# A change to a kernel

A Trainium2 kernel in raw Bass. Each change is traced through the code before it is run; then its result is given, and at the end why.

## The inputs

From the reference program:

~~~python
kernel_name = 'mk_early_fusion_d2_tok_img1024_r4_dbd7f9'
~~~

The reference program's inputs, by name, type and shape:

~~~text
x: float32 [16, 96, 96, 3]
txt: float32 [16, 77, 256]
L0_tok_W_proj: float32 [256, 768]
L0_tok_b_proj: float32 [256]
L0_tok_pos_emb: float32 [36, 256]
L0_attn_qkv_w: float32 [256, 768]
L0_attn_qkv_b: float32 [768]
L0_attn_out_w: float32 [256, 256]
L0_attn_out_b: float32 [256]
L0_ffn_up: float32 [8, 512, 256]
L0_ffn_gate: float32 [8, 512, 256]
L0_ffn_down: float32 [8, 256, 512]
L0_ffn_router: float32 [8, 256]
L0_ffn_w_up_s: float32 [512, 256]
L0_ffn_w_gate_s: float32 [512, 256]
L0_ffn_w_down_s: float32 [256, 512]
L1_attn_in_proj_w: float32 [512, 256]
L1_attn_in_proj_b: float32 [512]
L1_attn_conv_w: float32 [256, 1, 4]
L1_attn_conv_b: float32 [256]
L1_attn_x_proj_w: float32 [96, 256]
L1_attn_x_proj_b: float32 [96]
L1_attn_dt_proj_w: float32 [256, 64]
L1_attn_dt_proj_b: float32 [256]
L1_attn_A_log: float32 [1, 16]
L1_attn_D_param: float32 [256]
L1_attn_out_proj_w: float32 [256, 256]
L1_attn_out_proj_b: float32 [256]
L1_attn_skip_proj_w: float32 [256, 256]
L1_attn_skip_proj_b: float32 [256]
L1_ffn_clip_x: float32 [1]
L1_ffn_clip_down: float32 [1]
L1_ffn_w_gate: float32 [704, 256]
L1_ffn_w_up: float32 [704, 256]
L1_ffn_w_down: float32 [256, 704]
~~~

## The kernel

This version passes the check below. Parts that the changes do not touch are left out, as marked.

~~~python
from contextlib import ExitStack
import numpy as np
import concourse.bass as bass
from concourse import mybir
F32 = mybir.dt.float32
BF16 = mybir.dt.bfloat16
I32 = mybir.dt.int32
ALU = mybir.AluOpType
ACT = mybir.ActivationFunctionType
AX = mybir.AxisListType
P = 128
B, IMG, TXT, D = 16, 36, 77, 256
S = IMG + TXT
SROWS = S // 16 * 16
ATTN_LOADS = 9
T = B * S
KT = D // P
PATCH = 768
PK = PATCH // P
HEADS, HD = 16, 16
QUADS = HEADS // 4
# ... lines 22 to 35 left out
FFN, FT, FP = 704, 6, 128
FLAST = FFN - (FT - 1) * FP
QMAX = 127.0
ROUND = 1.5 * 2.0 ** 23
S4 = S + S % 2
AT_CONV, AT_SILU, AT_RANK, AT_RANK_OUT, AT_DT, AT_SOFTPLUS, AT_STEPS = 0, 1, 2, 3, 4, 4, 5
AT_GATE, AT_OUT, AT_RESID = 1, 1, 2
AT_NORMALISE, AT_TURN, AT_IN, AT_PAD = 4, 5, 6, 7
OPENING = 1
AT_SKIP = (3, 4)
FILL = (19, 2, 4)
FIRST_SEQS, OTHER_SEQS = slice(0, GB), slice(GB, B)
BUT_ONE_SEQS, ONE_SEQ = slice(0, B - 1), slice(B - 1, B)
ROUTER_BANKS = (0, 1, 3, 4)
TAIL_SEQS = 4
# ... lines 51 to 56 stand in the diff
C_ID, C_MQ, C_UP = 0, 128, 128 + S
C_REP = C_UP + S
C_E8 = C_REP + 32
C_K128 = C_E8 + EXPERTS
NK128 = (T + ETILE - 1) // ETILE
C_TILE = C_K128 + NK128
C_RES = C_TILE + ETILES
C_RES8 = C_RES + EXPERTS * B
C_TOKEN = C_RES8 + EXPERTS
C_NOBODY = C_TOKEN + B
NCONST = C_NOBODY + 1
class Seq:
    def __init__(self, eng, sem, base=0):
        self.eng, self.sem, self.base, self.n = eng, sem, base, 0
# ... lines 71 to 74 left out
        self.eng.wait_ge(self.sem, self.base + self.n)
    def step(self, instruction):
        self.done(instruction)
        self.wait()
def build(nc, a, out):
    ctx = ExitStack()
    with ctx:
        def sb(name, shape, dt=F32):
            return ctx.enter_context(nc.sbuf_tensor(name, shape, dt))
        def sem(name):
            return ctx.enter_context(nc.semaphore(name))
        ps = ctx.enter_context(nc.psum_tensor("ps", [P, 8, 512], F32))
# ... lines 87 to 93 stand in the diff
        round_at = sb("round_at", [P, 2])
        stats = sb("stats", [S, B, 6])
        lnt = sb("lnt", [S, 6, B])
        mean = sb("mean", [S, B])
        rstd = sb("rstd", [S, B])
        shift = sb("shift", [S, B])
        arena = sb("arena", [P, EXPERTS * EW])
        work = sb("work", [P, WORK])
        ident = const[:, C_ID:C_ID + P]
        def psb(bank):
            return ps[:, bank, :].bitcast(BF16)
        def decay_ps(n):
            return ps[:, 4 + n, 0:KT * N].rearrange("p (q s) -> p q s", s=S)
        def view(store, at, shape, parts=P):
            n = int(np.prod(shape))
            v = store[0:parts, at:at + n]
            if len(shape) > 1:
                names = "abcd"[:len(shape)]
                v = v.rearrange(f"p ({' '.join(names)}) -> p {' '.join(names)}", **{k: s for k, s in zip(names[1:], shape[1:])})
            return v
        class Place:
            def __init__(self, store, at=0):
                self.store, self.at = store, at
            def take(self, shape, parts=P):
                v = view(self.store, self.at, shape, parts)
# ... lines 119 to 136 left out
        xT = pl.take((KT, S))
# ... lines 138 to 140 left out
        probs = pl.take((QUADS, 4, S), S)
        probsT = pl.take((QUADS, 4, S), S)
        attn = pl.take((QUADS, S))
        rsum = pl.take((HEADS, 1), S)
        attn_n = pl.take((D,), S)
        attn_nT = pl.take((KT, S))
        assert pl.at <= WORK - D - 1
        zero = view(work, WORK - D - 1, (D + 1,))
        sh_w = sb("sh_w", [P, EW])
        xn2_all = sb("xn2", [P, B, D + 1])
        xn2_named = xn2_all[0:S]
        xn2 = xn2_named[:, :, 0:D]
# ... lines 153 to 158 stand in the diff
        rtop = pl.take((B, 1), S)
        rpick = pl.take((B, EXPERTS), S)
        chosen = pl.take((B, EXPERTS), S)
        prefix = pl.take((B, EXPERTS), S)
        total = pl.take((EXPERTS, B), S)
        summed = pl.take((EXPERTS, B), S)
        etiles = pl.take((EXPERTS, NK128), S)
        ecount = pl.take((EXPERTS,), S)
        esum = pl.take((EXPERTS,), S)
        ebase = pl.take((EXPERTS,), S)
        tile_ge = pl.take((ETILES, EXPERTS), S)
        tile_e = pl.take((ETILES,), S)
        slotf = pl.take((B,), S)
        s_gate = pl.take((2, 4 * S))
        raw_d = view(work, pl.at, (KT, FFN))
        s_hT = pl.take((HT, 4 * S))
        chosenb = sb("chosenb", [S, B, EXPERTS], BF16)
        upperb = sb("upperb", [S, S], BF16)
        onesb = sb("onesb", [S, S], BF16)
        slot = sb("slot", [S, B], I32)
        tile_expert = sb("tile_expert", [1, ETILES], I32)
# ... lines 180 to 187 left out
        slot_token = sb("slot_token", [P, ETILES], I32)
        apart = sb("apart", [P, ETILES])
        slots_in = nc.dram_tensor("slots_in", (SLOTS, D + 1), F32).ap()
        answers_e = nc.dram_tensor("answers_e", (T + SLOTS, D), F32).ap()
# ... lines 192 to 208 left out
        pl = Place(xT2_flat)
# ... lines 210 to 233 left out
        guq = sb("guq", [P, KT, 2 * FT * FP], BF16)
        gq, uq = guq[:, :, 0:FT * FP], guq[:, :, FT * FP:2 * FT * FP]
        dq = sb("dq", [FP, FT, D], BF16)
        wscale = sb("wscale", [P, 3, FT])
        winv = sb("winv", [P, 2 * FT])
        clips = sb("clips", [P, 2])
        clip_sig = sb("clip_sig", [P, 2])
        raw_gu = xn2_all[0:FP, :, 0:D]
        pl = Place(arena)
        hid = pl.take((FT, T), FP)
# ... lines 244 to 247 left out
        amax1 = pl.take((4,), 1)
        xscale = pl.take((2,))
        hscale = pl.take((2,))
        gscale = pl.take((FT,), FP)
        uscale = pl.take((FT,), FP)
        dscale = pl.take((D,))
        dcol = pl.take((KT,))
        diag_d = pl.take((KT, P))
        answer_f = [pl.take((D,), S) for _ in range(2)]
        xqf = [pl.take((4, D), S) for _ in range(2)]
        xqb = [pl.take((4 * D // 2,), S).bitcast(BF16).rearrange("p (b d) -> p b d", b=4) for _ in range(2)]
        xqT = pl.take((KT * T // 2,)).bitcast(BF16).rearrange("p (k t) -> p k t", k=KT)
# ... lines 260 to 266 stand in the diff
        qk_ps, qk_ready, v_ps, v_ready = sem("qk_ps"), sem("qk_ready"), sem("v_ps"), sem("v_ready")
        score_ps, negmax_ready = sem("score_ps"), sem("negmax_ready")
        probsT_ps, probs_ready, av_ps = sem("probsT_ps"), sem("probs_ready"), sem("av_ps")
        attn_copied, attnT_ps, rsum_ready, attn_ready = sem("attn_copied"), sem("attnT_ps"), sem("rsum_ready"), sem("attn_ready")
        attn_nT_ps, attn_nT_ready = sem("attn_nT_ps"), sem("attn_nT_ready")
        oproj_ps, resid1_ready, bias_added = sem("oproj_ps"), sem("resid1_ready"), sem("bias_added")
        kz_ready, turned_dve, turned_act = sem("kz_ready"), sem("turned_dve"), sem("turned_act")
        out_done, token_kept = sem("out_done"), sem("token_kept")
        moe_in, experts_in, slots_zeroed = sem("moe_in"), sem("experts_in"), sem("slots_zeroed")
        xn2_ready, xn2T_ps, xT2_ready = sem("xn2_ready"), sem("xn2T_ps"), sem("xT2_ready")
        logits_ps, route, chosen_ready, counts_ps, slots_ready = (sem("logits_ps"), sem("route"), sem("chosen_ready"),
                                                                 sem("counts_ps"), sem("slots_ready"))
# ... lines 279 to 311 left out
        def _(sp):
            for part in range(PK // 2):
                k = slice(2 * part, 2 * part + 2)
                sp.dma_start(tok_w[:, k, :], a["tok_w"][:, k, :]).then_inc(patch_in[part], 16)
                sp.dma_start(patches[:, k, :], a["patches"][:, k, :]).then_inc(patch_in[part], 16)
            sp.dma_start(tok_bias, a["tok_b"]).then_inc(tok_in, 16)
            sp.dma_start(pos, a["pos"]).then_inc(tok_in, 16)
            sp.dma_start(const[:, :], a["const"]).then_inc(const_in, 16)
            sp.dma_start(resid[IMG:S, :, :], a["txt"].rearrange("b s d -> s b d")).then_inc(txt_in, 16)
            for dst, name in ((qk_w, "qk_w"), (qk_b, "qk_b"), (v_w, "v_w"), (o_w, "o_w"), (head_mask, "head_mask")):
                sp.dma_start(dst, a[name]).then_inc(attn_in, 16)
            for dst, name in ((v_b, "v_b"), (o_b, "o_b")):
                sp.dma_start(dst[0:SROWS], a[name].broadcast_to([SROWS, D])).then_inc(attn_in, 16)
                sp.dma_start(dst[SROWS:S], a[name]).then_inc(attn_in, 16)
            for c, name in enumerate(("clip_x", "clip_h")):
                sp.dma_start(clips[:, c:c + 1], a[name].broadcast_to([P, 1])).then_inc(clip_in, 16)
# ... lines 328 to 334 stand in the diff
            for e in range(EXPERTS):
                sp.dma_start(arena[:, e * EW:(e + 1) * EW], a["ex_w"][e]).then_inc(experts_in, 16)
            sp.wait_ge(scattered, 16 * B)
            def load_tile(j, par, first):
                if not first:
                    sp.wait_ge(xgT_ps, j - 1)
                    sp.wait_ge(token_kept, 3 * j - 3)
                sp.dma_start(xg_named[par], slots_in[bass.ds(j * ETILE, ETILE), :]).then_inc(xg_in[par], 16)
            load_tile(0, 0, True)
            load_tile(1, 1, True)
            for n, name in enumerate(("f_gate", "f_up")):
                sp.dma_start(raw_gu[:, n * FT:(n + 1) * FT, :], a[name]).then_inc(ffn_in, 16)
            sp.wait_ge(sdown_ps, 8)
            for dst, name in ((in_w, "in_w"), (in_b, "in_b"), (conv_w, "conv_w"), (conv_b, "conv_b"), (rank_w, "rank_w"),
                              (rank_b, "rank_b"), (bc_w, "bc_w"), (bc_b, "bc_b"), (dt_w, "dt_w"), (dt_b, "dt_b"),
                              (d_par, "d_par"), (out_w, "out_w"), (skip_w, "skip_w"), (outskip_b, "outskip_b")):
                sp.dma_start(dst, a[name]).then_inc(ssm_in, 16)
            sp.dma_start(raw_d, a["f_down"]).then_inc(ffn_d_in, 16)
            sp.dma_start(a_neg, a["a_log"].broadcast_to([P, STATES])).then_inc(ssm_in, 16)
            with sp.Fori(0, (ETILES - 2) // 2) as i:
# ... lines 355 to 357 left out
            sp.wait_ge(wq_ready, 2 * FT)
            for par in range(2):
                sp.wait_ge(ey_out[par], 16 * (ETILES // 2))
            for n in range(B // 4):
                theirs = answers_e[4 * n * S:4 * (n + 1) * S].rearrange("(b s) d -> s b d", s=S)
                for rows in (slice(0, SROWS), slice(SROWS, S)):
                    sp.dma_start(xn2[rows, 4 * n:4 * n + 4, :], theirs[rows]).then_inc(gathered[n], 16)
            for g in range(GROUPS):
                par = g % 2
                sp.wait_ge(proj_ready, 4 * g + 2)
                sp.dma_start(c_rows[par], bc[STATES:2 * STATES, :]).then_inc(c_out, 16)
                sp.wait_ge(c_out, 16 * (g + 1))
                if g >= 2:
                    sp.wait_ge(read_ready, CHUNKS * (g - 1) + 2)
                sp.dma_start(c_all[par], c_rows[par].unsqueeze(0).broadcast_to([P, STATES, N])).then_inc(c_in[par], 16)
            for n in range(B // 2):
                sp.wait_ge(final_ready, 2 * n + 2)
                for rows in (slice(0, SROWS), slice(SROWS, S)):
                    sp.dma_start(out[2 * n:2 * n + 2, rows].rearrange("b s d -> s b d"), resid[rows, 2 * n:2 * n + 2, :]).then_inc(out_done, 16)
            sp.wait_ge(out_done, 16 * B)
        def pool_attention(pool):
            def spread_keys(b):
                pool.wait_ge(qk_ready, b + 1)
                pool.tensor_tensor(kz, qkT[:, KT:2 * KT, :].unsqueeze(2).broadcast_to([P, KT, 2, S]),
                                   head_mask.unsqueeze(1).unsqueeze(3).broadcast_to([P, KT, 2, S]), ALU.mult).then_inc(kz_ready, 1)
# ... lines 383 to 388 left out
            pool.wait_ge(pool_set, 7)
# ... lines 390 to 402 left out
        def pool_ssm(pool):
            def split(g, par):
                pool.wait_ge(proj_ready, 4 * g + 4)
                mid, low = slice(32, 64), slice(64, 96)
# ... lines 407 to 411 left out
            def step(g, par, c_loads, more=True):
                for c in range(CHUNKS):
                    k = g * CHUNKS + c
                    kp = c % 2
                    if more and c == 5:
# ... lines 417 to 423 left out
                    pool.tensor_tensor(read[kp], state[kp], c_all[par][:, 2 * c:2 * c + 2, :].unsqueeze(2).broadcast_to([P, 2, KT, N]), ALU.mult)\
# ... lines 425 to 435 left out
            step(GROUPS - 1, 1, 16 * (GROUPS // 2), more=False)
        @block.gpsimd
        def _(pool):
            pool.memset(zero[:, 0:D], 0.0).then_inc(pool_set, 1)
            pool.memset(onesf[:, :], 1.0).then_inc(pool_set, 1)
            pool.memset(round_at[:, 0:1], ROUND).then_inc(pool_set, 1)
            pool.memset(round_at[:, 1:2], -ROUND).then_inc(pool_set, 1)
            pool.memset(ones2[:, :], 1.0).then_inc(pool_set, 1)
            for half in vh:
                pool.memset(half, 1.0).then_inc(pool_set, 1)
# ... lines 446 to 451 left out
            def keep_tokens(j):
                pool.wait_ge(xg_in[j % 2], 16 * (j // 2) + 16)
                named = xg_named[j % 2][:, D:D + 1]
                pool.tensor_scalar(apart[:, j:j + 1], named, float(T), float(P * j), ALU.is_ge, ALU.mult).then_inc(token_kept, 1)
# ... lines 456 to 465 left out
                    .then_inc(ey_out[j % 2], 16)
                if j + 2 < ETILES:
                    keep_tokens(j + 2)
            pool.memset(xpad, 0.0).then_inc(pads_zero, 1)
            pool_ssm(pool)
            pool_ffn(pool)
        def act_rstd(act, turn, seqs=slice(0, B), load=True):
            if load:
                act.preload_act_table_set("natural_log_exp_and_others")
            act.wait_ge(dve_ln, LN_OPS * turn + LN_VAR)
            act.activation(lnt[:, 3, seqs], lnt[:, 2, seqs], ACT.Ln).then_inc(act_ln, 1)
# ... lines 477 to 485 stand in the diff
                    h = 4 * r + j
                    last = act.activation(probs[:, r, j], ps[0:S, 3 + r, j * S:(j + 1) * S], ACT.Exp, bias=negmax[:, h:h + 1])
                last.then_inc(probs_ready, 1)
            def turn_probs(b, r):
                act.wait_ge(probsT_ps, QUADS * b + r + 1)
                act.activation(probsT[:, r], ps[0:S, 3 + r, 0:4 * S].rearrange("p (j s) -> p j s", j=4), ACT.Copy).then_inc(turned_act, 1)
            def outputs(b):
                act.wait_ge(av_ps, b + 1)
                act.activation(attn, ps[:, 7, 0:QUADS * S].rearrange("p (r s) -> p r s", r=QUADS), ACT.Copy).then_inc(attn_copied, 1)
            def turn_back(b):
                act.wait_ge(attn_nT_ps, b + 1)
                act.activation(attn_nT, ps[:, 2, 0:KT * S].rearrange("p (k s) -> p k s", k=KT), ACT.Copy).then_inc(attn_nT_ready, 1)
# ... lines 498 to 505 stand in the diff
                    exps(b, r)
                for r in (2, 3):
                    turn_probs(b, r)
# ... lines 509 to 515 stand in the diff
            step(B - 1, more=False)
# ... lines 517 to 522 stand in the diff
                act.activation(resid[0:IMG, 2 * pair:2 * pair + 2, :],
                               ps[0:IMG, 4 + pair % 4, :].rearrange("p (b d) -> p b d", b=2), ACT.Copy).then_inc(img_ready, 1)
        def act_router(act):
            for b in range(B):
                if b == B - 1:
                    act_rstd(act, 2, ONE_SEQ, load=False)
                act.wait_ge(xn2T_ps, b + 1)
                act.activation(xT2[:, :, b * S:(b + 1) * S], ps[:, ROUTER_BANKS[b % 4], 0:KT * S].rearrange("p (k s) -> p k s", k=KT), ACT.Copy).then_inc(xT2_ready, 1)
        def act_shared(act):
            with act.Fori(0, (4 * HT) // 2) as i:
                n = 2 * i
                for par in range(2):
# ... lines 535 to 537 left out
        def act_experts(act):
            def turn(j, par):
                act.wait_ge(xgT_ps, j + 1)
                act.activation(xgT[par], ps[:, 0, 0:KT * ETILE].rearrange("p (k s) -> p k s", k=KT), ACT.Copy).then_inc(xgT_ready, 1)
# ... lines 542 to 544 left out
            def hidden(j):
                act.wait_ge(ehT_ps, j + 1)
                act.activation(e_hT, ps[:, 5, :].rearrange("p (m s) -> p m s", m=HT), ACT.Copy).then_inc(ehT_ready, 1)
            for j, bank in enumerate(FIRST_TURNS):
                act.wait_ge(xgT_ps, j + 1)
                act.activation(xgT[j], ps[:, bank, 0:KT * ETILE].rearrange("p (k s) -> p k s", k=KT), ACT.Copy).then_inc(xgT_ready, 1)
# ... lines 551 to 570 left out
        def act_weights(act, w):
            act.wait_ge(wqT_ps, w + 1)
            act.activation(guq[:, :, bass.ds(w * FP, FP)], psb(7)[:, 0:KT * FP].rearrange("p (k i) -> p k i", k=KT), ACT.Copy).then_inc(wqT_ready, 1)
        def act_weights_down(act):
            for n in range(FT // 2):
                act.wait_ge(wqT_ps, 2 * FT + n + 1)
                for m in range(2 * n, 2 * n + 2):
                    rows = slice(0, FP if m < FT - 1 else FLAST)
                    last = act.activation(dq[rows, m, :], ps[rows, 1 + n, m % 2 * D:(m % 2 + 1) * D], ACT.Copy)
                last.then_inc(wqT_ready, 1)
        def act_ffn(act):
# ... lines 582 to 587 left out
            def turn_x(g):
                for k in range(KT):
                    act.wait_ge(xqT_ps, KT * g + k + 1)
                    act.activation(xqT[:, k, g * 4 * S:(g + 1) * 4 * S].rearrange("p (b s) -> p b s", b=4),
                                   psb(2 * (g % 2) + k)[:, 0:4 * S4].rearrange("p (b s) -> p b s", b=4)[:, :, 0:S], ACT.Copy).then_inc(xqT_ready, 1)
            round_x(0)
            round_x(1)
            for g in range(FG):
                if g + 2 < FG:
                    round_x(g + 2)
                turn_x(g)
            act.wait_ge(fscale_ready, 2)
            act.sem_inc(fup_ready, 2)
            for i in range(FG * FT):
# ... lines 602 to 605 left out
                if i % 2 == 1:
                    act.wait_ge(fup_ps, i + 1)
                    act.activation(f_up[i // 2 % 2], ps[0:FP, 2 * pair + 1, 0:4 * S], ACT.Copy, scale=uscale[:, m:m + 1]).then_inc(fup_ready, 1)
# ... lines 609 to 613 left out
            for piece in range(B // 2):
                if piece + 1 < B // 2:
                    round_hid(piece + 1)
                if piece % 2 == 1:
                    act.wait_ge(hclip, piece + 1)
                    cols = slice(2 * piece * S, (2 * piece + 2) * S)
                    act.activation(hq[:, :, cols], hid[:, :, cols], ACT.Identity, bias=round_at[0:FP, 1:2]).then_inc(hq_odd, 1)
        def act_ssm(act):
            def turn(g, par):
                act.wait_ge(x3T_ps, g + 1)
                act.activation(x3T[par], ps[:, 0, 0:KT * N].rearrange("p (k s) -> p k s", k=KT), ACT.Copy).then_inc(x3T_ready, 1)
# ... lines 625 to 650 left out
            def projections(g, par, first=False):
# ... lines 652 to 655 left out
                for dst, rows in ((bc, 96), (bc_hi, 96), (bc3[par], 32)):
                    act.activation(dst[0:rows, :], ps[0:rows, 0, N:2 * N], ACT.Identity, bias=bc_b[0:rows, :]).then_inc(proj_ready, 1)
# ... lines 658 to 676 left out
            def step(g, par, more=True, before=True, turn_next=True):
                for c in range(CHUNKS):
                    if c < CHUNKS - 1:
                        decays(g, c + 1, par)
                    elif more:
# ... lines 682 to 684 left out
                    if more:
# ... lines 686 to 705 left out
            projections(0, 0, first=True)
            softplus(0)
            turn(1, 1)
            act.wait_ge(aneg_done, 2)
            decays(0, 0, 0, first=True)
            act.wait_ge(shift_ready, 1)
            step(0, 0, before=False)
            with act.Fori(0, (GROUPS - 4) // 2) as i:
                for half in range(2):
                    step(2 * i + 1 + half, 1 - half)
            step(GROUPS - 3, 1)
            step(GROUPS - 2, 0, turn_next=False)
# ... lines 718 to 723 stand in the diff
            act.activation(clip_sig[:, :], clips[:, :], ACT.Exp, scale=-1.0).then_inc(clip_exp, 1)
            act_attention(act)
            act_router(act)
            act_shared(act)
            act_experts(act)
            act_weights_down(act)
            act_rstd(act, 3, FIRST_SEQS)
            act_ssm(act)
            act_rstd(act, 6, LAST_SEQS, load=False)
            act_ffn(act)
        def dve_layernorm(dve, turn, seqs=slice(0, B)):
# ... lines 735 to 741 left out
            q.done(dve.tensor_scalar(lnt[:, 2, seqs], lnt[:, 2, seqs], 1.0 / D, EPS, ALU.mult, ALU.add))
            q.step(dve.tensor_tensor(lnt[:, 1, seqs], lnt[:, 1, seqs], lnt[:, 1, seqs], ALU.mult))
            q.step(dve.scalar_tensor_tensor(out=lnt[:, 2, seqs], in0=lnt[:, 1, seqs], scalar=0.25, in1=lnt[:, 2, seqs], op0=ALU.mult, op1=ALU.add))
            assert q.n == LN_VAR
            dve.wait_ge(act_ln, 2 * turn + 2)
            y, v, t = lnt[:, 3, seqs], lnt[:, 2, seqs], lnt[:, 4, seqs]
            q.step(dve.tensor_tensor(t, y, y, ALU.mult))
            q.step(dve.tensor_tensor(t, t, v, ALU.mult))
            q.step(dve.tensor_scalar(t, t, -0.5, 1.5, ALU.mult, ALU.add))
            q.step(dve.tensor_tensor(rstd[:, seqs], y, t, ALU.mult))
            assert q.n == LN_OPS
# ... lines 753 to 759 stand in the diff
            for m in range(KT):
# ... lines 761 to 767 stand in the diff
                    h = B // 2 * IMG
                    dve.tensor_tensor(tokT[:, m, c * h:(c + 1) * h].rearrange("p (b n) -> p b n", n=IMG),
                                      ps[:, 2 * m + c, 0:h].rearrange("p (b n) -> p b n", n=IMG),
                                      pos[:, m, :].unsqueeze(1).broadcast_to([P, B // 2, IMG]), ALU.add).then_inc(tokT_ready, 1)
            dve.wait_ge(txt_in, 16)
            for b in range(B):
                dve.wait_ge(img_ready, b // 2 + 1)
                dve.bn_stats(stats[:, b, :], resid[:, b, :]).then_inc(stats_done, 1)
            dve.wait_ge(stats_done, B)
        def dve_attention(dve):
            def normalise(b, first=False):
# ... lines 779 to 784 stand in the diff
                                  qk_b.unsqueeze(2).broadcast_to([P, 2 * KT, S]), ALU.add).then_inc(qk_ready, 1)
            def values(b, par):
                dve.wait_ge(v_ps, b + 1)
                dve.tensor_tensor(vh[par][:, :, 0:HD], ps[0:S, 0, 0:D].rearrange("p (h e) -> p h e", h=HEADS),
                                  v_b.rearrange("p (h e) -> p h e", h=HEADS), ALU.add).then_inc(v_ready, 1)
            def maxima(b):
                for r in range(QUADS):
                    dve.wait_ge(score_ps, QUADS * b + r + 1)
                    dve.tensor_reduce(negmax[:, 4 * r:4 * r + 4].unsqueeze(2), ps[0:S, 3 + r, 0:4 * S].rearrange("p (j s) -> p j s", j=4),
                                      AX.X, ALU.max, negate=True).then_inc(negmax_ready, 1)
            def turn_probs(b, r):
                dve.wait_ge(probsT_ps, QUADS * b + r + 1)
                dve.tensor_copy(probsT[:, r], ps[0:S, 3 + r, 0:4 * S].rearrange("p (j s) -> p j s", j=4)).then_inc(turned_dve, 1)
            def weigh(b):
                dve.wait_ge(attnT_ps, b + 1)
                heads = ps[0:S, 2, :].rearrange("p (h e) -> p h e", h=HEADS)
                dve.reciprocal(rsum, heads[:, :, HD:HD + 1]).then_inc(rsum_ready, 1)
                dve.wait_ge(rsum_ready, b + 1)
                dve.tensor_tensor(attn_n.rearrange("p (h e) -> p h e", h=HEADS), heads[:, :, 0:HD],
                                  rsum.broadcast_to([S, HEADS, HD]), ALU.mult).then_inc(attn_ready, 1)
            def add_resid(b):
                dve.wait_ge(oproj_ps, b + 1)
                dve.wait_ge(bias_added, b + 1)
                dve.tensor_tensor(resid[:, b, :], ps[0:S, 2, 0:D], resid[:, b, :], ALU.add).then_inc(resid1_ready, 1)
                dve.wait_ge(resid1_ready, b + 1)
                dve.bn_stats(stats[:, b, :], resid[:, b, :]).then_inc(stats_done, 1)
            def step(b, par, first=False, last=False, answer=True):
# ... lines 812 to 817 stand in the diff
                if not last:
                    queries_keys(b + 1)
                turn_probs(b, 1)
                if not first:
                    weigh(b - 1)
                if not last:
# ... lines 824 to 829 stand in the diff
            step(1, 1, answer=False)
            with dve.Fori(0, (B - 4) // 2) as i:
                for half in range(2):
                    step(2 * i + 2 + half, half)
            step(B - 2, 0)
            step(B - 1, 1, last=True)
            add_resid(B - 2)
            dve.wait_ge(stats_done, B + B - 1)
            dve_layernorm(dve, 1, BUT_ONE_SEQS)
            for b in range(TAIL_SEQS):
                dve_xn2(dve, b)
            weigh(B - 1)
# ... lines 842 to 849 left out
        def dve_router(dve):
# ... lines 851 to 857 left out
            q.step(dve.tensor_tensor(rpick, logits, rtop.broadcast_to([S, B, EXPERTS]), ALU.is_equal))
            e8 = const[0:S, C_E8:C_E8 + EXPERTS].unsqueeze(1).broadcast_to([S, B, EXPERTS])
            q.step(dve.tensor_tensor(rpick, rpick, e8, ALU.mult))
            q.step(dve.tensor_reduce(rtop, rpick, AX.X, ALU.min))
            q.step(dve.tensor_tensor(chosen, rtop.broadcast_to([S, B, EXPERTS]), e8, ALU.is_equal))
            assert q.n == CHOICE_OPS
            dve.tensor_copy(chosenb[:, :, :], chosen).then_inc(chosen_ready, 1)
        def dve_slots(dve):
# ... lines 866 to 869 left out
            q.step(dve.tensor_tensor_scan(summed.rearrange("p e b -> p (e b)"), const[0:S, C_RES:C_RES + EXPERTS * B],
                                          total.rearrange("p e b -> p (e b)"), 0.0, ALU.mult, ALU.add))
            q.step(dve.tensor_tensor(etiles, summed[:, :, B - 1:B].broadcast_to([S, EXPERTS, NK128]),
                                     const[0:S, C_K128:C_K128 + NK128].unsqueeze(1).broadcast_to([S, EXPERTS, NK128]), ALU.is_gt))
            q.step(dve.tensor_reduce(ecount, etiles, AX.X, ALU.add))
            q.step(dve.tensor_tensor_scan(esum, const[0:S, C_RES8:C_RES8 + EXPERTS], ecount, 0.0, ALU.mult, ALU.add))
            q.done(dve.tensor_tensor(ebase, esum, ecount, ALU.subtract))
            q.done(dve.tensor_tensor(summed, summed, total, ALU.subtract))
            q.step(dve.tensor_tensor(tile_ge, const[0:S, C_TILE:C_TILE + ETILES].unsqueeze(2).broadcast_to([S, ETILES, EXPERTS]),
                                     esum.unsqueeze(1).broadcast_to([S, ETILES, EXPERTS]), ALU.is_ge))
            q.step(dve.tensor_reduce(tile_e, tile_ge, AX.X, ALU.add))
            q.done(dve.tensor_scalar(tile_expert[:, :], tile_e[0:1, :], float(EXPERTS - 1), None, ALU.min))
            q.step(dve.scalar_tensor_tensor(out=summed, in0=ebase.unsqueeze(2).broadcast_to([S, EXPERTS, B]), scalar=float(ETILE),
# ... lines 883 to 1039 left out
        def dve_ssm_tables(dve):
# ... lines 1041 to 1047 left out
            dve.tensor_copy(pick, const[0:96, C_REP:C_REP + 32].unsqueeze(2).broadcast_to([96, 32, P])).then_inc(pick_done, 1)
        def dve_ssm(dve):
# ... lines 1050 to 1073 left out
            def drives(g, c, par):
# ... lines 1075 to 1078 left out
                dve.tensor_tensor(drive[kp], dx[par].unsqueeze(1).broadcast_to([P, 2, KT, N]),
                                  ps[:, 2 + kp, 0:2 * N].rearrange("p (n s) -> p n s", n=2).unsqueeze(2).broadcast_to([P, 2, KT, N]),
# ... lines 1081 to 1100 left out
            def step(g, par, more=True, before=True, turn_next=True):
                for c in range(CHUNKS):
# ... lines 1103 to 1108 left out
                    if more and c == AT_STEPS:
                        steps(g + 1, 1 - par)
                    if not more:
# ... lines 1112 to 1135 left out
            step(GROUPS - 1, 1, more=False, turn_next=False)
# ... lines 1137 to 1149 left out
        def pe_tokens(pe):
# ... lines 1151 to 1161 left out
            pe.wait_ge(const_in, 16)
# ... lines 1163 to 1171 left out
        def pe_attention(pe):
            def turn_x(b, after_v=True):
                pe.wait_ge(xn_ready, b + 1)
                if after_v:
                    pe.wait_ge(v_ready, b)
                for k in range(KT):
                    last = pe.transpose(ps[:, 0, k * S:(k + 1) * S], xn[:, k * P:(k + 1) * P], ident[0:S, 0:S])
                last.then_inc(xnT_ps, 1)
            def queries_keys(b):
                pe.wait_ge(xT_ready, b + 1)
                for t in range(2 * KT):
                    for k in range(KT):
                        last = pe.matmul(ps[:, 1, t * S:(t + 1) * S], qk_w[:, k, t, :], xT[:, k, :],
                                         start=k == 0, stop=k == KT - 1, skip_group_check=True)
                last.then_inc(qk_ps, 1)
            def values(b):
                for k in range(KT):
                    last = pe.matmul(ps[0:S, 0, 0:D], xT[:, k, :], v_w[:, k, :], start=k == 0, stop=k == KT - 1, skip_group_check=True)
                last.then_inc(v_ps, 1)
            def scores(b, first=False):
                pe.wait_ge(kz_ready, b + 1)
                for t in range(KT):
                    for r in range(QUADS):
                        if t == 0 and not first:
                            pe.wait_ge((turned_dve, turned_act)[r // 2], 2 * (b - 1) + r % 2 + 1)
# ... lines 1197 to 1205 stand in the diff
                    last = pe.transpose(ps[0:S, 3 + r, j * S:(j + 1) * S], probs[:, r, j, :], ident[0:S, 0:S])
                last.then_inc(probsT_ps, 1)
            def weighted(b, par):
                pe.wait_ge(v_ready, b + 1)
                pe.wait_ge(turned_dve, 2 * b + 2)
                pe.wait_ge(turned_act, 2 * b + 2)
                for r in range(QUADS):
                    for j in range(4):
                        c = slice(32 * j, 32 * j + 32)
                        last = pe.matmul(ps[c, 7, r * S:(r + 1) * S], vh[par][:, 4 * r + j, :], probsT[:, r, j, :],
                                         start=True, stop=True, tile_position=(0, 32 * j), skip_group_check=True)
                last.then_inc(av_ps, 1)
            def turn_heads(b, first=False):
# ... lines 1219 to 1221 left out
                for r in range(QUADS):
# ... lines 1223 to 1234 left out
            def step(b, par, back=True, more=True, first_back=False, answer=True):
# ... lines 1236 to 1240 left out
                if more:
                    turn_x(b + 1)
                turn_probs(b, 0)
                if more:
                    queries_keys(b + 1)
                turn_probs(b, 1)
                if back:
                    turn_heads(b - 1, first_back)
                turn_probs(b, 2)
                turn_probs(b, 3)
                if more:
                    values(b + 1)
# ... lines 1253 to 1259 stand in the diff
            queries_keys(0)
            values(0)
            step(0, 0, back=False, answer=False)
            step(1, 1, first_back=True, answer=False)
            with pe.Fori(0, (B - 4) // 2) as i:
                for half in range(2):
                    step(2 * i + 2 + half, half)
            step(B - 2, 0)
            step(B - 1, 1, more=False)
            project(B - 2)
            weighted(B - 1, 1)
# ... lines 1271 to 1278 left out
        def pe_score(pe, b):
            pe.wait_ge(xT2_ready, b + 1)
            for k in range(KT):
                last = pe.matmul(ps[0:S, 7, b * EXPERTS:(b + 1) * EXPERTS], xT2[:, k, b * S:(b + 1) * S], router_w[:, k, :],
                                 start=k == 0, stop=k == KT - 1, skip_group_check=True)
# ... lines 1284 to 1304 left out
        def pe_shared(pe):
            pe.wait_ge(xT2_ready, B)
            def group(g, counts=False, turns=False):
# ... lines 1308 to 1317 left out
                for m in range(HT):
# ... lines 1319 to 1321 left out
                    for pair in range(2):
                        if m == 0:
                            pe.wait_ge(sresid_ready, 2 * g + pair + 1)
                        for r in range(2):
                            b = 2 * pair + r
                            last = pe.matmul(ps[0:S, pair, r * D:(r + 1) * D], s_hT[:, m, b * S:(b + 1) * S],
                                             sh_w[:, DOWN + m * D:DOWN + (m + 1) * D], start=m == 0 and r == 0, stop=m == HT - 1,
                                             skip_group_check=True)
# ... lines 1330 to 1393 left out
        def pe_weights(pe, w, par):
            pe.wait_ge(wq_ready, w + 1)
            pe.wait_ge(wqT_ready, w + 2)
            for k in range(KT):
                last = pe.transpose(psb(7)[:, k * FP:(k + 1) * FP], w_int[par][:, k * P:(k + 1) * P], identb[0:FP, 0:FP])
            last.then_inc(wqT_ps, 1)
        def pe_weights_down(pe):
            pe.wait_ge(wq_ready, 2 * FT + 1)
            pe.wait_ge(eh_ready, ETILES)
            for n in range(FT // 2):
                for m in range(2 * n, 2 * n + 2):
                    rows = FP if m < FT - 1 else FLAST
                    for k in range(KT):
                        at = m % 2 * D + k * P
                        last = pe.transpose(ps[0:rows, 1 + n, at:at + P], raw_d[:, k, m * FP:m * FP + rows], ident)
                last.then_inc(wqT_ps, 1)
        def pe_ffn(pe):
            def keep_busy(products):
                for _ in range(products):
                    pe.matmul(ps[:, 4, 0:4 * S], identb[:, :], xqT[:, 0, 0:4 * S], start=True, stop=True)
# ... lines 1414 to 1419 left out
            for g in range(FG):
                pe.wait_ge(xq_ready, g + 1)
                for k in range(KT):
                    if g > 1:
                        pe.wait_ge(xqT_ready, KT * (g - 2) + k + 1)
                    for r in range(4):
                        last = pe.transpose(psb(2 * (g % 2) + k)[:, r * S4:r * S4 + S], xqb[g % 2][:, r, k * P:(k + 1) * P], identb[0:S, 0:S])
# ... lines 1427 to 1442 left out
            for k in range(KT):
                last = pe.matmul(ps[:, 6, k * P:(k + 1) * P], onesf[:, :], diag_d[:, k, :], start=True, stop=True, skip_group_check=True)
            last.then_inc(dscaleT_ps, 1)
            keep_busy(12)
            for b in range(B):
# ... lines 1448 to 1450 left out
                for m in range(FT):
                    rows = slice(0, FP if m < FT - 1 else FLAST)
                    last = pe.matmul(ps[0:S, b % 4, 0:D], hq[rows, m, b * S:(b + 1) * S], dq[rows, m, :], start=m == 0, stop=m == FT - 1)
                last.then_inc(fdown_ps, 1)
        def pe_ssm(pe):
# ... lines 1456 to 1466 left out
            def project_in(g, par, half, first=False):
# ... lines 1468 to 1470 left out
                for m in range(half * KT, half * KT + KT):
                    for k in range(KT):
                        last = pe.matmul(ps[:, 1 - m // KT, m % KT * N:(m % KT + 1) * N], in_w[:, k, m * P:(m + 1) * P], x3T[par][:, k, :],
                                         start=k == 0, stop=k == KT - 1, skip_group_check=True)
                    if m % KT == KT - 1:
                        last.then_inc((xin_ps, res_ps)[m // KT], 1)
            def convolve(g):
                pe.wait_ge(xpad_ready, KT * g + KT)
                for m in range(KT):
                    for t in range(TAPS):
                        last = pe.matmul(ps[:, 1, m * N:(m + 1) * N], conv_diag[:, m, t, :], xpad[:, m, :, t:t + S],
                                         start=t == 0, stop=t == TAPS - 1, skip_group_check=True)
                last.then_inc(conv_ps, 1)
            def project_x(g, par):
                pe.wait_ge(xc_ready, KT * g + KT)
                pe.wait_ge(res_ready, KT * g + KT)
                for w, rows, at in ((rank_w, RANK, 0), (bc_w, 96, N)):
                    for k in range(KT):
                        last = pe.matmul(ps[0:rows, 0, at:at + N], w[:, k, :], xc[par][:, k, :], start=k == 0, stop=k == KT - 1,
                                         skip_group_check=True)
                last.then_inc(proj_ps, 1)
            def project_dt(g):
                pe.wait_ge(proj_ready, 4 * g + 1)
                for m in range(KT):
                    last = pe.matmul(ps[:, 1, m * N:(m + 1) * N], dt_w[:, m * P:(m + 1) * P], rankT, start=True, stop=True, skip_group_check=True)
                last.then_inc(dt_ps, 1)
            def spread(g, c, par):
# ... lines 1498 to 1502 left out
                for n in range(2):
                    last = pe.matmul(ps[:, 2 + kp, n * N:(n + 1) * N], pick[:, 2 * c + n, :], bc3[par], start=True, stop=True, skip_group_check=True)
                last.then_inc(b_ps, 1)
            def reduce(g, c, par):
                k, kp = g * CHUNKS + c, c % 2
                if c == 0:
                    pe.wait_ge(yT_ready, g + 1)
                    for m in range(KT):
                        pe.matmul(ps[:, 6, m * N:(m + 1) * N], d_diag[:, m, :], xc[par][:, m, :], start=m == 0, stop=False,
                                  skip_group_check=True)
                if c < CHUNKS - 1:
                    pe.wait_ge(pair_ready, (CHUNKS - 1) * g + c + 1)
                    pe.matmul(ps[:, 6, 0:KT * N], ident, read[kp][:, 0].rearrange("p k s -> p (k s)"), start=False,
                              stop=False, skip_group_check=True).then_inc(read_used, 1)
                else:
                    pe.wait_ge(read_ready, k + 3)
                    for n in range(2):
                        last = pe.matmul(ps[:, 6, 0:KT * N], ident, read[kp][:, n].rearrange("p k s -> p (k s)"), start=False,
                                         stop=n == 1, skip_group_check=True)
                    last.then_inc(read_used, 1)
            def skip(g, par, r):
                if r == 0:
                    pe.matmul(ps[0:S, 7, 0:GB * D].rearrange("p (b d) -> p b d", b=GB), ones2[:, 0:S],
                              outskip_b.unsqueeze(1).broadcast_to([2, GB, D]), start=True, stop=False, skip_group_check=True)
                for k in range(KT):
                    pe.matmul(ps[0:S, 7, r * D:(r + 1) * D], x3T[par][:, k, r * S:(r + 1) * S], skip_w[:, k, :], start=False,
                              stop=False, skip_group_check=True)
            def project_out(g):
                pe.wait_ge(yT_ready, g + 2)
                for r in range(GB):
                    for k in range(KT):
                        last = pe.matmul(ps[0:S, 7, r * D:(r + 1) * D], yT[:, k, r * S:(r + 1) * S], out_w[:, k, :], start=False,
                                         stop=k == KT - 1, skip_group_check=True)
                last.then_inc(ssm_ps, 1)
            def step(g, par, more=True, before=True, turn_next=True):
                for c in range(CHUNKS):
                    if c < CHUNKS - 1:
                        spread(g, c + 1, par)
                    elif more:
# ... lines 1542 to 1546 left out
                    if more:
# ... lines 1548 to 1560 left out
                    if more and c == AT_RANK:
# ... lines 1562 to 1586 left out
            step(GROUPS - 1, 1, more=False, turn_next=False)
# ... lines 1588 to 1599 left out
def _constants():
    c = np.zeros((P, NCONST), np.float32)
    c[:, C_ID:C_ID + P] = np.eye(P)
    q, k = np.arange(S)[:, None], np.arange(S)[None, :]
    c[:S, C_MQ:C_MQ + S] = np.where(k > q, NEG, 0.0)
# ... lines 1605 to 1612 left out
    c[:, C_NOBODY] = T + np.arange(P)
# ... lines 1614 to 1616 left out
def _layout(x, n):
# ... lines 1618 to 1620 left out
    a["tok_w"] = _tiles(n["L0_tok_W_proj"].T)
    a["tok_b"] = n["L0_tok_b_proj"].reshape(KT, P).T
    a["pos"] = _tiles(n["L0_tok_pos_emb"].T)
# ... lines 1624 to 1626 left out
    a["qk_b"] = qkv_b[:2 * D].reshape(2 * KT, P).T
    heads = np.array([8 * (j // 2) + 2 * r + j % 2 for r in range(QUADS) for j in range(4)])
# ... lines 1629 to 1632 left out
    a["router_w"] = _tiles(n["L0_ffn_router"].T)
    def expert(gate, up, down):
        return np.concatenate([_tiles(w.T).reshape(P, -1) for w in (up, gate, down)], axis=1)
# ... lines 1636 to 1639 left out
    a["in_w"], a["in_b"] = _tiles(m["in_proj_w"].T), m["in_proj_b"].reshape(2 * KT, P).T
    a["conv_w"] = m["conv_w"].reshape(KT, P, TAPS).transpose(1, 0, 2)
    a["conv_b"] = m["conv_b"].reshape(KT, P).T
    a["rank_w"], a["rank_b"] = _tiles(m["x_proj_w"][:RANK].T), m["x_proj_b"][:RANK, None]
    a["bc_w"] = _tiles(np.tile(m["x_proj_w"][RANK:], (3, 1)).T)
    a["bc_b"] = np.tile(m["x_proj_b"][RANK:], 3)[:, None]
    a["dt_w"], a["dt_b"] = m["dt_proj_w"].T, m["dt_proj_b"].reshape(KT, P).T
    a["a_log"], a["d_par"] = m["A_log"], m["D_param"].reshape(KT, P).T
    a["out_w"], a["skip_w"] = _tiles(m["out_proj_w"].T), _tiles(m["skip_proj_w"].T)
# ... lines 1649 to 1654 left out
    a["const"] = _constants()
# ... lines 1656 to 1667 left out
~~~

## The check

Each version is built for the chip and then run in the instruction-level simulator with its race detector on. The run must end, and the outputs must be finite and agree with the reference within bounds. A version can fail by a data race, a semaphore race, a deadlock, NaN or inf, wrong values, a read of memory that it has not written, or a refusal by the build. The simulator fills memory that was never written with NaN and refuses most reads of bytes that still belong to an earlier tile.

## Change 1, to the kernel above

~~~diff
--- before.py
+++ after.py
@@ -51,6 +51,7 @@
 FIRST_TURNS = (2, 7)
 EARLY_SEQS, LAST_SEQS = slice(0, B - GB), slice(B - GB, B)
 FG = 4
+CASTS = 3 + (P // 32) ** 2
 ETILE = 128
 ETILES = (T + EXPERTS * (ETILE - 1)) // ETILE
 SLOTS = ETILES * ETILE
@@ -87,7 +88,6 @@
         resid = sb("resid", [S, B, D])
         const = sb("const", [P, NCONST])
         identb = sb("identb", [P, P], BF16)
-        mask_q = sb("mask_q", [S, S], BF16)
         ones2 = sb("ones2", [2, P])
         ones = ones2[0:1, :]
         onesf = sb("onesf", [P, P])
@@ -153,6 +153,9 @@
         xT2_flat = sb("xT2", [P, KT * T])
         xT2 = xT2_flat[:, :].rearrange("p (k t) -> p k t", k=KT)
         kz = view(xT2_flat, 0, (KT, 2, S))
+        last_rows = KT * T - QUADS * S
+        pick_q = view(xT2_flat, last_rows, (QUADS * S // 2,)).bitcast(BF16).rearrange("p (r s) -> p r s", r=QUADS)
+        mask_q = view(xT2_flat, last_rows + QUADS * S // 2, (QUADS * S // 2,)).bitcast(BF16).rearrange("p (r s) -> p r s", r=QUADS)
         pl = Place(work)
         router_w = sb("router_w", [P, KT, EXPERTS])
         logits = pl.take((B, EXPERTS), S)
@@ -260,7 +263,7 @@
         pl4 = Place(work)
         hq = pl4.take((FT * T // 2,), FP).bitcast(BF16).rearrange("p (m t) -> p m t", m=FT)
         const_in, tok_in, txt_in, attn_in = sem("const_in"), sem("tok_in"), sem("txt_in"), sem("attn_in")
-        cast_done, pool_set = sem("cast_done"), sem("pool_set")
+        cast_done, mask_done, pool_set = sem("cast_done"), sem("mask_done"), sem("pool_set")
         tok_ps, tokT_ready, tokback_ps, img_ready = sem("tok_ps"), sem("tokT_ready"), sem("tokback_ps"), sem("img_ready")
         stats_done, dve_ln, act_ln = sem("stats_done"), sem("dve_ln"), sem("act_ln")
         xn_ready, xnT_ps, xT_ready = sem("xn_ready"), sem("xnT_ps"), sem("xT_ready")
@@ -328,7 +331,7 @@
             for dst, name in ((router_w[:, :, :], "router_w"), (sh_w[:, :], "sh_w")):
                 sp.dma_start(dst, a[name]).then_inc(moe_in, 16)
             sp.wait_ge(pool_set, 1)
-            sp.wait_ge(cast_done, 4 + KT + 2)
+            sp.wait_ge(cast_done, CASTS + KT + 2)
             sp.dma_start(slots_in.rearrange("(t p) d -> p t d", p=P),
                          zero.unsqueeze(1).broadcast_to([P, ETILES, D + 1])).then_inc(slots_zeroed, 16)
             sp.wait_ge(tokback_ps, B // 2)
@@ -477,9 +480,6 @@
             act.wait_ge(act_ln, 2 * turn + 1)
             act.activation(lnt[:, 3, seqs], lnt[:, 3, seqs], ACT.Exp, scale=-0.5).then_inc(act_ln, 1)
         def act_attention(act):
-            def turn_x(b):
-                act.wait_ge(xnT_ps, b + 1)
-                act.activation(xT, ps[:, 0, 0:KT * S].rearrange("p (k s) -> p k s", k=KT), ACT.Copy).then_inc(xT_ready, 1)
             def exps(b, r):
                 act.wait_ge(negmax_ready, QUADS * b + r + 1)
                 for j in range(4):
@@ -498,8 +498,6 @@
             def step(b, back=True, more=True):
                 for r in range(2):
                     exps(b, r)
-                if more:
-                    turn_x(b + 1)
                 if back:
                     outputs(b - 1)
                 for r in range(2, QUADS):
@@ -509,7 +507,6 @@
                 if back:
                     turn_back(b - 1)
             act.wait_ge(attn_in, ATTN_LOADS * 16)
-            turn_x(0)
             step(0, back=False)
             with act.Fori(0, B - 2) as i:
                 step(i + 1)
@@ -517,6 +514,11 @@
             outputs(B - 1)
             act_rstd(act, 1, BUT_ONE_SEQS)
             turn_back(B - 1)
+        def act_masks(act):
+            act.wait_ge(const_in, 16)
+            for r in range(QUADS):
+                for j in range(QUADS):
+                    act.activation(mask_q[32 * r:32 * r + 32, j, :], const[32 * j:32 * j + 32, C_MQ:C_MQ + S], ACT.Copy).then_inc(mask_done, 1)
         def act_tokens(act):
             for pair in range(B // 2):
                 act.wait_ge(tokback_ps, pair + 1)
@@ -718,6 +720,7 @@
             step(GROUPS - 1, 1, more=False, turn_next=False)
         @block.scalar
         def _(act):
+            act_masks(act)
             act_tokens(act)
             act_rstd(act, 0)
             act.wait_ge(clip_in, 2 * 16)
@@ -753,7 +756,9 @@
         def dve_tokens(dve):
             dve.wait_ge(const_in, 16)
             dve.tensor_copy(identb[:, :], ident).then_inc(cast_done, 1)
-            dve.tensor_copy(mask_q[:, :], const[0:S, C_MQ:C_MQ + S]).then_inc(cast_done, 1)
+            for r in range(QUADS):
+                for j in range(QUADS):
+                    dve.tensor_copy(pick_q[32 * r:32 * r + 32, j, :], const[32 * j:32 * j + 32, C_ID:C_ID + S]).then_inc(cast_done, 1)
             dve.tensor_copy(upperb[:, :], const[0:S, C_UP:C_UP + S]).then_inc(cast_done, 1)
             dve.memset(onesb[:, :], 1.0).then_inc(cast_done, 1)
             dve.wait_ge(tok_in, 32)
@@ -761,7 +766,7 @@
                 dve.tensor_scalar(pos[:, m, :], pos[:, m, :], tok_bias[:, m:m + 1], None, ALU.add).then_inc(cast_done, 1)
             dve.tensor_copy(zero[:, D:D + 1], const[:, C_NOBODY:C_NOBODY + 1]).then_inc(cast_done, 1)
             dve.tensor_copy(xn2_named[:, :, D], const[0:S, C_TOKEN:C_TOKEN + B]).then_inc(cast_done, 1)
-            dve.wait_ge(cast_done, 4 + KT)
+            dve.wait_ge(cast_done, CASTS + KT)
             for m in range(KT):
                 for c in range(2):
                     dve.wait_ge(tok_ps, 2 * m + c + 1)
@@ -779,6 +784,9 @@
                 if not first:
                     dve.wait_ge(xnT_ps, b)
                 dve.tensor_scalar(xn, resid[:, b, :], mean[:, bass.ds(b, 1)], rstd[:, bass.ds(b, 1)], ALU.subtract, ALU.mult).then_inc(xn_ready, 1)
+            def turn_x(b):
+                dve.wait_ge(xnT_ps, b + 1)
+                dve.tensor_copy(xT, ps[:, 0, 0:KT * S].rearrange("p (k s) -> p k s", k=KT)).then_inc(xT_ready, 1)
             def queries_keys(b):
                 dve.wait_ge(qk_ps, b + 1)
                 dve.tensor_tensor(qkT, ps[:, 1, 0:2 * KT * S].rearrange("p (t s) -> p t s", t=2 * KT),
@@ -812,6 +820,8 @@
                 if not last:
                     normalise(b + 1)
                 maxima(b)
+                if not last:
+                    turn_x(b + 1)
                 if answer:
                     add_resid(b - 2)
                 turn_probs(b, 0)
@@ -824,6 +834,7 @@
                     values(b + 1, 1 - par)
             dve.wait_ge(attn_in, ATTN_LOADS * 16)
             normalise(0, first=True)
+            turn_x(0)
             queries_keys(0)
             values(0, 0)
             step(0, 0, first=True, answer=False)
@@ -1197,9 +1208,14 @@
                         rows = slice(32 * r, 32 * r + 32)
                         pe.matmul(ps[0:S, 3 + r, 2 * t * S:2 * (t + 1) * S], qkT[rows, t, :], kz[rows, t, :, :],
                                   start=t == 0, stop=False, tile_position=(32 * r, 0), skip_group_check=True)
-                for r in range(QUADS):
-                    pe.matmul(ps[0:S, 3 + r, 0:4 * S], identb[0:S, 0:S], mask_q[:, :].unsqueeze(1).broadcast_to([S, 4, S]),
-                              start=False, stop=True, skip_group_check=True).then_inc(score_ps, 1)
+                for j in range(QUADS):
+                    for r in range(QUADS):
+                        rows, keys = slice(32 * r, 32 * r + 32), slice(32 * j, S)
+                        last = pe.matmul(ps[0:S, 3 + r, 0:4 * S].rearrange("p (h s) -> p h s", h=4)[:, :, keys], pick_q[rows, j, :],
+                                         mask_q[rows, j, keys].unsqueeze(1).broadcast_to([32, 4, S - 32 * j]), start=False,
+                                         stop=j == QUADS - 1, tile_position=(32 * r, 0), skip_group_check=True)
+                        if j == QUADS - 1:
+                            last.then_inc(score_ps, 1)
             def turn_probs(b, r):
                 pe.wait_ge(probs_ready, QUADS * b + r + 1)
                 for j in range(4):
@@ -1253,7 +1269,8 @@
                 if back:
                     turn_back(b - 1)
             pe.wait_ge(attn_in, ATTN_LOADS * 16)
-            pe.wait_ge(cast_done, 4)
+            pe.wait_ge(cast_done, CASTS)
+            pe.wait_ge(mask_done, QUADS * QUADS)
             pe.wait_ge(pool_set, 7)
             pe.wait_ge(img_ready, B // 2)
             turn_x(0, after_v=False)
~~~

### Trace

1. The hunks in order.
   - `CASTS = 3 + (P // 32) ** 2` is 19.
   - The own buffer `mask_q` [S, S] goes.
   - `pick_q` and `mask_q` become bf16 views at the end of `xT2_flat`.
   - A semaphore `mask_done` is new.
   - SP's wait on `cast_done` becomes CASTS + KT + 2.
   - ACT loses `turn_x` (its definition, the call in `step`, the opening call).
   - ACT gains `act_masks`: 16 copies, run first.
   - DVE makes 16 `pick_q` copies in place of one mask copy, and its own wait becomes CASTS + KT.
   - DVE gains `turn_x`, called once at the start and in `step` after `maxima`.
   - PE's mask product becomes 16 products of 32 rows, into banks 3 to 6.
   - PE's opening waits are CASTS and 16 on `mask_done`.

2. Space and views. S = 113, T = 1808, KT*T = 3616 words. `last_rows` = 3616 - 452 = 3164. Each view takes QUADS*S // 2 = 226 words, which is 452 bf16 = 4 x 113, so the rearrange divides exactly. `pick_q` is words 3164 to 3389 and `mask_q` 3390 to 3615, ending at the buffer's end. `kz` is words 0 to 451, so the three are disjoint. Row j starts 226*j bytes in, a multiple of 2. The Trainium skill's SBUF page asks only that an operand start at a multiple of its element size, so odd S costs at most a DVE mode.

3. Counts on `cast_done`. DVE issues identb (1), 16 picks (17), `upperb` (18), `onesb` (19): CASTS. Then `pos` twice (21), `zero` (22), `xn2_named` (23). SP wants 19 + 2 + 2 = 23, DVE wants 21, PE wants 19. All increments come from one engine, whose queue is strict FIFO, so 19 cannot be reached without the picks. Printed waits all moved; a smaller threshold in an unseen line would only be met earlier, and the tables PE now reads are guarded by the printed 19.

4. Counts on `mask_done`. Two loops of 4, one increment each, make 16; PE waits for `QUADS * QUADS` = 16. ACT first does `act.wait_ge(const_in, 16)`, and SP loads `const` without waiting on ACT. No cycle arises from putting `act_masks` ahead of `act_tokens`.

5. Are all bytes of both tables written, with finite data? For j = 3 the source is const[96:128], beyond S = 113. `const` is [P, NCONST], loaded whole, and `_constants` starts from zeros: rows 113 to 127 of the mask are 0 by `c[:S, C_MQ:...]`, and identity rows 113 to 127 have their ones in columns beyond C_ID + S. Destinations 32r..32r+32, r = 0..3, fill 128 partitions. No NaN reaches the products. Each copy has one SBUF input, and partitions start at 0, 32, 64 or 96 on both sides.

6. Values of the mask product. For (r, j) the product adds, at query q and key k, the sum over p of I[32j+p, q] * M[32j+p, k]. That is M[q, k] where q lies in 32j..32j+31 and zero elsewhere. Keys run over `slice(32 * j, S)`: 113, 81, 49 and 17 of them. Is something lost for k < 32j? There q >= 32j > k, and `np.where(k > q, NEG, 0.0)` gives 0. Summing j = 0..3 covers every q up to 112. NEG is rounded to bf16 as in the removed copy. The values agree.

7. PSUM accumulation. In bank 3+r, t = 0 has start=True, clearing the bank and writing columns 0 to 225; t = 1 has start=False onto clear bits in 226 to 451 and overwrites. All 452 columns then have bits set, so all four mask products add. Output shape [113, 4, S-32j] matches the rhs [32, 4, S-32j], at most 452 columns within one bank.

8. Row tiles. The skill's PSUM page warns that different row tiles may not access one bank at the same time. Here r fixes both `tile_position=(32 * r, 0)` and bank 3+r, so concurrent neighbours hit different banks, and row tile r alone touches bank 3+r. Operands start at partition 32r, as the tile demands. `score_ps` rises at j = 3 in the order r = 0..3; matmuls complete in program order, so `maxima` at QUADS*b + r + 1 still means bank 3+r is whole.

9. Reuse of `xT2`'s end. Word 3164 is 1808 + 12*113, so `act_router` overwrites the tables at b = 12..15, k = 1. Can PE still be reading them? ACT reaches `act_router` after `outputs(B - 1)`, which waits `av_ps` for B, raised by `weighted(B - 1, 1)`, which PE issues after its last scores. That closes the reuse against PE's reads and, through PE's earlier waits, against DVE's writes. `Place(xT2_flat)` members are in lines left out; nothing is guessed about them.

10. The moved `turn_x`: bank 0. DVE waits `xnT_ps` for b + 1, reads bank 0, raises `xT_ready`. PE's `queries_keys(b)` waits for that before `values(b)` writes bank 0 again. The next transposes wait `v_ready`, raised by DVE's `values`. Thus DVE's read never meets a PE write there.

11. The moved `turn_x`: `xT`. Writing `xT` for b + 1 needs `xnT_ps` >= b + 2, whose transposes follow PE's `values(b)`, the last reader of the old `xT`. Completion in program order makes this a true order. DVE calls are 1 + 15 = 16, matching PE's.

12. Could the new DVE position deadlock? At b = 0: `normalise(1)` raises `xn_ready` to 2; `maxima(0)` needs PE's scores; `turn_x(1)` needs PE's `turn_x(1)`, which waits `xn_ready` 2 and `v_ready` 1, given by `values(0, 0)` in the prologue. At b = 5: `xn_ready` 7 comes from this step's `normalise(6)`, `v_ready` 6 from the previous step. PE's transposes precede its `turn_probs(b, 0)`, so they do not need DVE's later `turn_probs`. PE's lines 1236 to 1240 before `turn_x` are left out; visible pieces such as `scores` wait on `turned_dve` of b - 1. At b = 15 `last` skips it, and PE has `more=False`.

13. Waits ACT loses with `turn_x`. `exps` rests on `negmax_ready`, downstream of `score_ps`, itself after PE's reads of the previous `probs`. `turn_probs`, `outputs` and `turn_back` each carry their own wait on PE. None leaned on `xnT_ps`.

14. Weighing. The riskiest new access is the pair of tables living inside `xT2_flat`, closed by `act.wait_ge(av_ps, b + 1)` in `outputs(B - 1)`; next is DVE waiting on PE mid-step, closed by the order in step 12. Leftover doubt lies in the omitted lines. The forecast is that the version passes.

Verdict before the run: it passes the check (chance of passing: 88 in 100).

### Result

The version passed the check. It also gave the right result on a Trainium2 chip.

## Why change 1 passed

A near version failed with a semaphore race:

~~~text
SemaphoreRace: DVE (I-2069) waits for semaphore $104 cast_done >= 37, which can be met by DVE (I-2044) (incremented it to 1), DVE (I-2045) (incremented it to 2), DVE (I-2046) (incremented it to 3), DVE (I-2047) (incremented it to 4), DVE (I-2048) (incremented it to 5), DVE (I-2049) (incremented it to 6), DVE (I-2050) (incremented it to 7), DVE (I-2051) (incremented it to 8), DVE (I-2052) (incremented it to 9), DVE (I-2053) (incremented it to 10), DVE (I-2054) (incremented it to 11), DVE (I-2055) (incremented it to 12), Activation (I-965) (incremented it to 13), Activation (I-966) (incremented it to 14), Activation (I-967) (incremented it to 15), Activation (I-968) (incremented it to 16), Act [cut]
~~~

From that version to this one:

~~~diff
--- before.py
+++ after.py
@@ -52,5 +52,5 @@
 EARLY_SEQS, LAST_SEQS = slice(0, B - GB), slice(B - GB, B)
 FG = 4
-CASTS = 3 + 2 * (P // 32) ** 2
+CASTS = 3 + (P // 32) ** 2
 ETILE = 128
 ETILES = (T + EXPERTS * (ETILE - 1)) // ETILE
@@ -264,5 +264,5 @@
         hq = pl4.take((FT * T // 2,), FP).bitcast(BF16).rearrange("p (m t) -> p m t", m=FT)
         const_in, tok_in, txt_in, attn_in = sem("const_in"), sem("tok_in"), sem("txt_in"), sem("attn_in")
-        cast_done, pool_set = sem("cast_done"), sem("pool_set")
+        cast_done, mask_done, pool_set = sem("cast_done"), sem("mask_done"), sem("pool_set")
         tok_ps, tokT_ready, tokback_ps, img_ready = sem("tok_ps"), sem("tokT_ready"), sem("tokback_ps"), sem("img_ready")
         stats_done, dve_ln, act_ln = sem("stats_done"), sem("dve_ln"), sem("act_ln")
@@ -519,5 +519,5 @@
             for r in range(QUADS):
                 for j in range(QUADS):
-                    act.activation(mask_q[32 * r:32 * r + 32, j, :], const[32 * j:32 * j + 32, C_MQ:C_MQ + S], ACT.Copy).then_inc(cast_done, 1)
+                    act.activation(mask_q[32 * r:32 * r + 32, j, :], const[32 * j:32 * j + 32, C_MQ:C_MQ + S], ACT.Copy).then_inc(mask_done, 1)
         def act_tokens(act):
             for pair in range(B // 2):
@@ -1271,4 +1271,5 @@
             pe.wait_ge(attn_in, ATTN_LOADS * 16)
             pe.wait_ge(cast_done, CASTS)
+            pe.wait_ge(mask_done, QUADS * QUADS)
             pe.wait_ge(pool_set, 7)
             pe.wait_ge(img_ready, B // 2)
~~~

The place where it could most easily have broken is the counting of table writes made by two engines. DVE fills `pick_q` and ACT fills `mask_q`. Here every printed `cast_done` increment comes from DVE, and ACT's sixteen copies raise `mask_done`. PE waits for both: `pe.wait_ge(cast_done, CASTS)`, which is 19, and `pe.wait_ge(mask_done, QUADS * QUADS)`, which is 16. ScalarE and VectorE queues are strict FIFO by the Trainium skill's PSUM page, so each count names a fixed set of finished copies.

The near version had ACT raise `cast_done` too, with CASTS = 35. DVE's wait was then 35 + KT = 37, the number in the message, whose list mixes DVE and Activation ids. The printed increments total 16 + 23 = 39, so 37 can be met by 16 from ACT and 21 from DVE, or by 14 and 23. Such a wait races when an increment it did not count is ordered neither after the wait nor after the increments it counted; in either case here the two left out are ordered after neither, and the message reports the race.

The trace in hindsight. The forecast was right. Step 3 decided it with "All increments come from one engine", and step 4 counted `mask_done` to 16. Recounted: CASTS 19, SP's wait 23, DVE's wait 21, table words 3164 to 3615, key widths 113, 81, 49 and 17, and 16 DVE `turn_x` calls against PE's 16. Step 14 named the tables inside `xT2_flat` as the riskiest access; the near version's run shows the semaphore split was another real risk, which step 3 had closed. Steps 9 and 12 left doubt over the omitted `Place(xT2_flat)` members and PE's lines before its `turn_x`. The simulator pass shows no race or deadlock from either in its run, and the chip run gave the right result.

To carry over. When set-up work is split between two engines, check that each semaphore's increments come from the compute instructions of one in-order engine, or that the wait needs all of them, or that each increment it does not count is ordered after the wait or after the increments it counts, since otherwise a partial total may not say whose writes are finished.
